# A change to a kernel

A Trainium2 kernel in raw Bass. Each change is traced through the code before it is run; then its result is given, and at the end why.

## The inputs

The reference program's inputs, by name, type and shape:

~~~text
x: float32 [6250, 256]
src: int32 [100000]
dst: int32 [100000]
edge_weight: float32 [100000]
L0_mix_W_qk: float32 [2, 256, 256]
L0_mix_b_qk: float32 [2, 256]
L0_mix_W_v: float32 [256, 256]
L0_mix_b_v: float32 [256]
L0_mix_gamma: float32 [256]
L0_mix_beta: float32 [256]
L0_ffn_gamma: float32 [256]
L0_ffn_beta: float32 [256]
L0_ffn_Wr: float32 [256, 8]
L0_ffn_br: float32 [8]
L0_ffn_W1: float32 [8, 256, 512]
L0_ffn_b1: float32 [8, 512]
L0_ffn_W2: float32 [8, 512, 256]
L0_ffn_b2: float32 [8, 256]
~~~

## The kernel

This version passes the check below. Parts that the changes do not touch are left out, as marked.

~~~python
from contextlib import ExitStack
import concourse.bass as bass
from concourse import mybir
F32 = mybir.dt.float32
BF16 = mybir.dt.bfloat16
I32 = mybir.dt.int32
U32 = mybir.dt.uint32
ALU = mybir.AluOpType
ACT = mybir.ActivationFunctionType
AX_X = mybir.AxisListType.X
P = 128
PI = 3.141592653589793
# ... lines 13 to 16 left out
def gnn_layer(nc, x, src, dst, edge_weight, W_qk, b_qk, W_v, b_v, bn_gamma, bn_beta,
              gamma, beta, Wr, br, W1, b1, W2, b2, out):
    N, D = x.shape
    NE = src.shape[0]
    NX, _, H = W1.shape
    KB = D // P
    NT = (N + P - 1) // P
    FULL = N // P
    TAIL = N - FULL * P
# ... lines 26 to 32 left out
    G = 4
    NOROW = 512.0
    LEVELS = 6
    NEWT = 2 * LEVELS
    FB = 4
    GRP = 4 * P
    STRIDE = N + P + 22
# ... lines 40 to 45 stand in the diff
    ctx = ExitStack()
    with ctx:
        def sb(name, shape, dt=F32):
            return ctx.enter_context(nc.sbuf_tensor(name, shape, dt))
        def sem(name):
            return ctx.enter_context(nc.semaphore(name))
# ... lines 52 to 57 left out
        send_d = dram("send_d", [(NX + 1) * STRIDE, DM])
# ... lines 59 to 82 left out
        x2_all = x_all
        xnT = R2[:, :].rearrange("p (k n) -> p k n", k=KB)
# ... lines 85 to 90 left out
        PT = prep(KB, D)
        lam = prep(KB, D)
        stats = prep(NT, 6)
        w1s = R3[:, 0:NX * KB * H].rearrange("p (e k h) -> p e k h", e=NX, k=KB)
# ... lines 95 to 122 left out
        col0b = chunk(D, dt=BF16)
        soft = Carve(R4)
# ... lines 125 to 137 stand in the diff
        moe = Carve(R2)
        b2B = moe(NX, D)
        w1c = [moe(KB, H) for _ in range(2)]
# ... lines 141 to 147 left out
        ident = sb("ident", [P, P])
        identb = sb("identb", [P, P], BF16)
        tri = sb("tri", [P, P])
        trib = sb("trib", [P, P], BF16)
        ones = sb("ones", [P, P])
        onesb = sb("onesb", [P, P], BF16)
# ... lines 154 to 161 left out
        sought_in = sb("sought_in", [P, G])
# ... lines 163 to 180 stand in the diff
        run_m = sb("run_m", [P, KB])
# ... lines 182 to 192 left out
        poff = sb("poff", [P, 1])
# ... lines 194 to 201 stand in the diff
        topf = sb("topf", [P, 4, 8])
        oh = sb("oh", [P, 2 * 4, NX])
        slotf = sb("slotf", [P, 2 * 4])
        sel = sb("sel", [P, 2 * 4, NX])
        mskb = sb("mskb", [P, 5, NX], BF16)
        slot8 = sb("slot8", [P, 4, NX])
        base8 = sb("base8", [P, NX])
        reg8 = sb("reg8", [P, NX])
        slot_now = [sb(f"slot_now{b}", [P, 2 * 4], U32) for b in range(2)]
        tokens = sb("tokens", [P, 4])
        padf = sb("padf", [P, NX])
        padu = sb("padu", [P, NX], U32)
        topd = sb("topd", [P, NT])
# ... lines 215 to 220 left out
        second = sb("second", [P, 2])
# ... lines 222 to 231 stand in the diff
        for n in ("const consts edges wload xld0 xld1 xld2 xld3 xld4 xld5 xld_tail sines cnt_ready poff_ready counts_own dve act pool pe recs_out ends_in "
# ... lines 233 to 243 stand in the diff
        def chain(eng, s):
            n = [0]
            def link(ins):
                n[0] += 1
                ins.then_inc(s, 1)
                eng.wait_ge(s, n[0])
            link.n = n
            return link
        def at_least(eng, s, v):
            if not isinstance(v, int) or v > 0:
                eng.wait_ge(s, v)
        def settle(eng):
            eng.sem_inc(S["dve_settled"] if eng is nc.vector else S["pool_settled"], 1)
        def bcast_row(ap, n):
            return ap.rearrange("(a n) -> a n", a=1).broadcast_to([P, n])
        sub, v1, v2, v3, lim, isj, sg, twin, dj, tgt, oth, cs, co, csb, cob, single, lastw = [fld[:, i, :] for i in range(17)]
# ... lines 260 to 265 stand in the diff
        NG12 = FULL // 4
        xg_src = x[0:FULL * P, :].rearrange("(t p) d -> p t d", p=P)
        @block.sync
        def _(sp):
            for i, c in enumerate(range(0, FULL, 8)):
                sp.dma_start(x_all[:, c:c + 8, :], xg_src[:, c:c + 8, :]).then_inc(S[f"xld{i}"], 16)
            sp.dma_start(x_all[0:TAIL, FULL, :], x[FULL * P:N, :]).then_inc(S["xld_tail"], 16)
# ... lines 273 to 282 stand in the diff
            sp.dma_start(theta, edge_weight.rearrange("(p l) -> p l", p=EP)).then_inc(S["edges"], 16)
            with nc.allow_non_contiguous_dma(reason="one column of a small vector"):
                sp.dma_start(b1c[:, :, :].rearrange("p e c -> p (e c)"), b1.rearrange("e (c p) -> p (e c)", p=P)).then_inc(S["b1_loaded"], 16)
            sp.wait_ge(S["recs_out"], 1)
            sp.dma_start(incl_out, incl[:, :]).then_inc(S["reserve"], 16)
            with nc.allow_non_contiguous_dma(reason="four words per partition"):
                sp.dma_start(ends_d, incl.rearrange("p (c l) -> p c l", l=BL)[:, :, BL - 1]).then_inc(S["reserve"], 16)
            sp.wait_ge(S["sines"], 2)
            sp.dma_start(rec_d.rearrange("(p l) r -> p (l r)", p=EP), rec.rearrange("p l r -> p (l r)")).then_inc(S["reserve"], 16)
            sp.wait_ge(S["reserve"], 48)
            sp.wait_ge(S["xn_ready"], NG12 + 1)
            sp.dma_start(ends, ends_d.rearrange("a b -> (a b)").rearrange("(o n) -> o n", o=1).broadcast_to([P, NB])).then_inc(S["ends_in"], 16)
            sp.wait_ge(S["bn_ok"], 1)
            sp.wait_ge(S["recs_in"], 2 * 16 * G)
            sp.wait_ge(S["rows_in"], 3 * 16 * G)
            for e in range(NX):
                if e:
                    sp.wait_ge(S["w_loaded"], 32 * e)
                sp.dma_start(w1s[:, e], W1[e].rearrange("(k p) h -> p k h", p=P)).then_inc(S["w_loaded"], 16)
                sp.dma_start(w2s[:, e], W2[e].rearrange("(k p) d -> p k d", p=P)).then_inc(S["w_loaded"], 16)
            sp.wait_ge(S["consts"], 1)
# ... lines 304 to 325 stand in the diff
                r = sp.value_load(ttab[0:1, 1, bass.ds(i, 1)], min_val=0, max_val=(NX + 1) * STRIDE - P)
                sp.dma_start(xm[b], send_d[bass.ds(r, P), :]).then_inc(S[f"xm{b}"], 16)
# ... lines 328 to 330 left out
            with sp.Fori(1, pairs) as k:
                for b in range(2):
                    sp.wait_ge(S["xmT_psum"], k * 2 + (b - 1))
                    sp.wait_ge(S["dest_ready"], k * 2 + (b - 1))
# ... lines 335 to 352 left out
        def _(pool):
# ... lines 354 to 427 left out
            def gather_steps(k):
# ... lines 429 to 437 left out
                for g in range(G):
                    nc.gpsimd.indirect_dma_start(
                        out=recs[:, g, :], out_offset=None, in_=rec_d,
                        in_offset=bass.IndirectOffsetOnAxis(ap=idx[:, 1, g:g + 1], axis=0)).then_inc(S["recs_in"], 16)
# ... lines 442 to 489 left out
            pool.sem_inc(S["B_ready"], 1)
            with pool.Fori(0, n) as k:
# ... lines 492 to 509 stand in the diff
                    out=send_d, out_offset=bass.IndirectOffsetOnAxis(ap=padu[:, e:e + 1], axis=0),
                    in_=zrow[:, :], in_offset=None).then_inc(S["pads"], 16)
            def send_back(i, b, k):
                at_least(pool, S[f"ysc{b}"], k * 16)
                pool.wait_ge(S["dest_ready"], i + 1)
                nc.gpsimd.tensor_copy(dest_now[b][:, :], dest_u[:, bass.ds(i, 1)]).then_inc(S["dest_copied"], 1)
                pool.wait_ge(S["dest_copied"], i + 1)
# ... lines 517 to 521 left out
            pool.wait_ge(S["tiles_ready"], 1)
# ... lines 523 to 529 left out
        def _(act):
# ... lines 531 to 537 stand in the diff
                    last = nc.scalar.activation(junk[:, g, :], ends, ACT.Sign, bias=sought[:, g:g + 1], scale=-1.0,
# ... lines 539 to 553 left out
            def exps(q, W=GRP):
# ... lines 555 to 557 left out
                for kb in range(KB):
                    last = nc.scalar.activation(ex[:, kb, 0:W], bank[2 + kb][:, 0:W], ACT.Exp,
                                                bias=ebias[:, kb:kb + 1], accum_out=gsum[:, kb:kb + 1])
# ... lines 561 to 590 left out
            def better(k, lv):
                into = Yt if lv < LEVELS - 1 else Jt
# ... lines 593 to 623 left out
                better(k, 5)
# ... lines 625 to 666 stand in the diff
                act.wait_ge(S["xmT_psum"], i + 1)
                nc.scalar.activation(xmT[b], bank[b][:, 0:D], ACT.Copy).then_inc(S["xmT_done"], 1)
            def moe_gelu(i, b):
                e = act.value_load(ttab[0:1, 0, bass.ds(i, 1)], min_val=0, max_val=NX - 1)
                at_least(act, S["y_psum"], i)
                for c in range(H // P):
                    if c % 2 == 0:
                        act.wait_ge(S["h_psum"], i * 2 + (c // 2 + 1))
                    last = nc.scalar.activation(hT[b][:, c, :], bank[2 + 2 * b + c // 2][:, (c % 2) * P:(c % 2 + 1) * P], ACT.Gelu,
                                                bias=b1c[:, bass.ds(e, 1), c])
# ... lines 677 to 682 left out
            act.wait_ge(S["tiles_ready"], 1)
# ... lines 684 to 705 left out
        def _(dve):
            link = chain(dve, S["dve"])
            TT, TS, STT = nc.vector.tensor_tensor, nc.vector.tensor_scalar, nc.vector.scalar_tensor_tensor
# ... lines 709 to 719 left out
            link(nc.vector.bn_aggr(mv[0:TAIL, FULL, :], stats[0:TAIL, FULL, :]))
            dve.sem_inc(S["xstats_ok"], 1)
            nc.vector.memset(run_m[:, :], -1e30)
# ... lines 723 to 729 stand in the diff
            def norm_rows(q, b, W=GRP):
                nt, r = (W + P - 1) // P, W % P or P
                at_least(dve, S["mix_psum"], q - 2)
# ... lines 733 to 764 left out
            def weighted_sum(q):
                dve.wait_ge(S["mix_psum"], q + 1)
                for kb in range(KB):
                    last = STT(Pacc[:, kb, :], Pacc[:, kb, :], alpha2[:, kb:kb + 1], bank[6][:, kb * D:(kb + 1) * D],
                               ALU.mult, ALU.add)
# ... lines 770 to 775 stand in the diff
                    weighted_sum(q - 1)
                turned_exps(q, TAIL if const and q == NG12 else GRP)
                if not const or q + 2 <= NG12:
# ... lines 779 to 804 left out
            nc.vector.tensor_copy(n_groups_i[:, :], small[0:1, 1:2]).then_inc(S["ngroups"], 1)
# ... lines 806 to 812 left out
            for kb in range(KB):
                last = TS(Pacc[:, kb, :], Pacc[:, kb, :], rsum[:, kb:kb + 1], None, ALU.mult)
# ... lines 815 to 823 stand in the diff
            link(last)
            for kb in range(KB):
                last = nc.vector.bn_stats(stats[:, kb, :], lam[:, kb, :])
# ... lines 827 to 831 left out
            dve.sem_inc(S["lamstats_ok"], 1)
# ... lines 833 to 838 left out
            for kb in range(KB):
                last = TS(bn[:, kb, :], lam[:, kb, :], bnb_c[:, kb:kb + 1], None, ALU.add)
            link(last)
            dve.sem_inc(S["bn_ok"], 1)
# ... lines 843 to 848 stand in the diff
            n = dve.value_load(n_groups_i[0:1, 0:1], min_val=1, max_val=4 * NE)
# ... lines 850 to 963 left out
                apply_m(n, g)
# ... lines 965 to 1093 stand in the diff
            nc.vector.tensor_copy(padu[:, :], padf[:, :]).then_inc(S["pads_ready"], 1)
            tl(TT(ntile[:, 0, :], base8[:, :], reg8[:, :], ALU.subtract))
# ... lines 1096 to 1113 left out
            dve.sem_inc(S["tiles_ready"], 1)
            dve.wait_ge(S["wexp_done"], 1)
            tl(TS(w_a[:, :], wexp[:, :], 1.0, None, ALU.add))
            tl(nc.vector.reciprocal(w_a[:, :], w_a[:, :]))
# ... lines 1118 to 1123 stand in the diff
                dve.wait_ge(S[f"xm{b}"], uses * 16 + 16)
                TS(second[:, b:b + 1], xm[b][:, D + 1:D + 2], tacc[:, 0, bass.ds(i, 1)], -float(N), ALU.is_equal,
                   ALU.mult).then_inc(S["second_own"], 1)
                dve.wait_ge(S["second_own"], i + 1)
                TT(dest_u[:, bass.ds(i, 1)], second[:, b:b + 1], xm[b][:, D:D + 1], ALU.add).then_inc(S["dest_ready"], 1)
# ... lines 1129 to 1139 left out
            def moe_step(i, b, k, left=3):
                const = isinstance(i, int)
# ... lines 1142 to 1171 left out
        def _(pe):
            link = chain(pe, S["pe"])
            mm, tr = nc.tensor.matmul, nc.tensor.transpose
# ... lines 1175 to 1207 left out
            def mix_step(q, b):
                const = isinstance(q, int)
# ... lines 1210 to 1237 left out
            for db in range(KB):
# ... lines 1239 to 1244 stand in the diff
            n = pe.value_load(n_groups_i[0:1, 0:1], min_val=1, max_val=4 * NE)
# ... lines 1246 to 1251 left out
            def apply_v(k, g):
                pe.wait_ge(S["M_done"], k * G + (g + 1))
# ... lines 1254 to 1340 left out
                apply_m(n, g)
# ... lines 1342 to 1407 stand in the diff
                pe.wait_ge(S[f"xm{b}"], uses * 16 + 16)
                at_least(pe, S["xmT_done"], i - 1)
# ... lines 1410 to 1431 left out
            def moe_step(i, b, k, left=3):
                const = isinstance(i, int)
# ... lines 1434 to 1466 left out
~~~

## The check

Each version is built for the chip and then run in the instruction-level simulator with its race detector on. The run must end, and the outputs must be finite and agree with the reference within bounds. A version can fail by a data race, a semaphore race, a deadlock, NaN or inf, wrong values, a read of memory that it has not written, or a refusal by the build. The simulator fills memory that was never written with NaN and refuses most reads of bytes that still belong to an earlier tile.

## Change 1, to the kernel above

~~~diff
--- before.py
+++ after.py
@@ -40,6 +40,8 @@
     MT = (2 * N + P - 1) // P + NX
     MT += MT % 2
     DM = D + 2
+    DC = D + 2 * NX
+    NXF = 4
     LEAST = ((2 * N + P - 1) // P + 1) // 2
     SPARE = 1
     assert EP * EL == NE and EL % BL == 0 and TAIL and D == 2 * P and H % P == 0
@@ -125,13 +127,14 @@
         xng = [soft(4, D) for _ in range(3)]
         wk, wv, Pacc, wq, wqT, bn = [soft(KB, D) for _ in range(6)]
         bvB = soft(D)
-        addrow = Pacc[:, 0, :]
-        addhi = Pacc[:, 1, 0:P].bitcast(BF16)
+        soft.at = 7184 - KB * D
+        addrow = Pacc.rearrange("p k d -> p (k d)")[:, 0:DC]
+        addhi = Pacc.rearrange("p k d -> p (k d)")[:, DC:DC + DC // 2].bitcast(BF16)
+        turned0 = soft(KB, D)
         late = Carve(R4)
         xt = [late(4, D) for _ in range(2)]
-        stg = [late(KB, GRP) for _ in range(2)]
-        xf = [late(4, DM) for _ in range(2)]
-        xfT = late(KB, GRP)
+        xf = [late(4, DM) for _ in range(NXF)]
+        assert late.at <= 7184 - KB * D
         fin = Carve(R3)
         ya = [fin(4, D) for _ in range(FB)]
         yc = [fin(4, D) for _ in range(FB)]
@@ -163,18 +166,21 @@
         seen = sb("seen", [P, 2, G])
         found = sb("found", [P, 3, G])
         Mrot = sb("Mrot", [P, KB, D])
-        comb = sb("comb", [P, KB, D])
+        comb = sb("comb", [P, KB, DC])
         small = sb("small", [P, 16])
         bq_c = sb("bq_c", [P, KB])
         bk_c = sb("bk_c", [P, KB])
         bng_c = sb("bng_c", [P, KB])
         bnb_c = sb("bnb_c", [P, KB])
-        gamB = sb("gamB", [P, D])
-        betB = sb("betB", [P, D])
+        gam_c = sb("gam_c", [P, KB])
+        bet_c = sb("bet_c", [P, KB])
         wr_s = sb("wr_s", [P, KB, NX])
+        wrg = sb("wrg", [P, KB, NX])
+        add_c = sb("add_c", [P, KB])
+        stdv = sb("stdv", [P, NT])
         brB = sb("brB", [P, NX])
         b1c = sb("b1c", [P, NX, H // P])
-        addparts = sb("addparts", [96, D], BF16)
+        addparts = sb("addparts", [96, DC], BF16)
         mv = sb("mv", [P, NT, 2])
         rstd = sb("rstd", [P, NT])
         nmr = sb("nmr", [P, NT])
@@ -194,8 +200,9 @@
         st2 = sb("st2", [P, 4, 6])
         mv2 = sb("mv2", [P, 4, 2])
         dev = sb("dev", [P, 4])
-        scl = sb("scl", [P, 4])
-        shift = sb("shift", [P, 4])
+        scl = sb("scl", [P, 2, 4])
+        shift = sb("shift", [P, 2, 4])
+        raw = sb("raw", [P, 2, 4, NX])
         lg = sb("lg", [P, 4, NX])
         top = sb("top", [P, 4, 8])
         topi = sb("topi", [P, 4, 8], U32)
@@ -222,10 +229,12 @@
         dest_now = [sb(f"dest_now{b}", [P, 1], U32) for b in range(2)]
         pairs_i = sb("pairs_i", [1, 2], I32)
         ttab = sb("ttab", [1, 2, MT], I32)
-        bank = [ctx.enter_context(nc.psum_tensor(f"bank{i}", [P, 512], F32)) for i in range(8)]
+        twin_banks = [ctx.enter_context(nc.psum_tensor(f"banks{i}", [P, 1024], F32)) for i in range(4)]
+        bank = [twin_banks[i // 2][:, 512 * (i % 2):512 * (i % 2) + 512] for i in range(8)]
+        sums = [twin_banks[i][:, :].rearrange("p (t n) -> p t n", t=2)[:, :, 0:DC] for i in range(3)]
         o1 = [bank[h][:, 0:2 * P].rearrange("p (c n) -> p c n", c=2) for h in range(2)]
         o2 = [bank[2 + h][:, 0:2 * P].rearrange("p (c n) -> p c n", c=2) for h in range(2)]
-        gb = [bank[5 + h][:, :].rearrange("p (c n) -> p c n", c=2) for h in range(2)]
+        gb = [bank[5 + h].rearrange("p (c n) -> p c n", c=2) for h in range(2)]
         TB, apV, misc = bank[4], bank[5], bank[7]
         apM = [bank[6][:, 0:D], bank[5][:, D:2 * D]]
         S = {}
@@ -233,11 +242,11 @@
                   "xn_ready xT_psum xT_done keys_psum ebias_ready exp_done exT_psum exT_done "
                   "mix_psum mix_acc LT_psum o1_psum W_done o2_psum Y_done V_psum V_done M_psum M_done "
                   "blk_seen rows_in pos_seen recs_in sought_next found_own flds_own flds_ready TB_psum marks_ready Lready B_own B_ready GT_psum GT_done Rt_ready ST_ready Y_ready D_psum D_done "
-                  "reserve ngroups comb_pe comb_dve parts_own x2_psum stg_done x2_done "
-                  "std_need std_done scl_ready z_ready xf_ready xfT_psum xfT_done lg_psum msk_ready rank_psum slot_ready "
-                  "w_loaded bias_loaded pads_ready pads zeros_out tiles_ready sc00 sc01 sc02 sc03 sc10 sc11 sc12 sc13 xt0 xt1 xm0 xm1 dest_ready dest_copied "
+                  "reserve ngroups combT_ok comb_pe comb_dve parts_own setup_own wrg_ok x2_psum x2_done "
+                  "std_need std_done scl_ready z_ready msk_ready rank_psum slot_ready b1_psum "
+                  "w_loaded bias_loaded pads_ready pads zeros_out tiles_ready sc0 sc1 sc2 sc3 w1_scaled xt0 xt1 xm0 xm1 dest_ready dest_copied "
                   "xmT_psum xmT_done w1_own b1_loaded h_psum hT_done y_psum y_done ysc0 ysc1 "
-                  "back0 back1 back2 back3 out0 out1 out2 out3 sum_a fin_done wexp_need wexp_done x_own r_own t_own tail_own tokens_next second_own "
+                  "back0 back1 back2 back3 out0 out1 out2 out3 sum_a fin_done wexp_need wexp_done x_own r_own t_own second_own "
                   "scan_ok angles_ok xstats_ok pn_ok pT_ok lamstats_ok bn_ok chunk_init_ok dve_settled pool_settled idx_set empty_group swap_ready swapped").split():
             S[n] = sem("s_" + n)
         block = ctx.enter_context(nc.Block())
@@ -260,6 +269,8 @@
         posA, posB = pos[:, 0, :], pos[:, 1, :]
         c_t, c_o, c_cs, c_co, c_last = [cur[:, i, :] for i in range(5)]
         PERF = 7
+        def sent_by(q, b):
+            return sum(16 * 2 * (4 if j < NG12 else 1) for j in range(q) if j % NXF == b)
         def over_tiles(v, nt):
             return v.rearrange("p (a d) -> p a d", a=1).broadcast_to([v.shape[0], nt, v.shape[1]])
         THIRD = (FULL // 4 - 3) // 9
@@ -273,10 +284,10 @@
             for dstt, s in ((wq, W_qk[0]), (wk, W_qk[1]), (wv, W_v)):
                 sp.dma_start(dstt, s.rearrange("(k p) e -> p k e", p=P)).then_inc(S["wload"], 16)
             sp.dma_start(wr_s[:, :, :], Wr.rearrange("(k p) e -> p k e", p=P)).then_inc(S["wload"], 16)
-            for dstt, s in ((bq_c, b_qk[0]), (bk_c, b_qk[1]), (bng_c, bn_gamma), (bnb_c, bn_beta)):
+            for dstt, s in ((bq_c, b_qk[0]), (bk_c, b_qk[1]), (bng_c, bn_gamma), (bnb_c, bn_beta), (gam_c, gamma), (bet_c, beta)):
                 with nc.allow_non_contiguous_dma(reason="one column of a small vector"):
                     sp.dma_start(dstt[:, :], s.rearrange("(k p) -> p k", p=P)).then_inc(S["wload"], 16)
-            for dstt, s, n in ((bvB, b_v, D), (gamB, gamma, D), (betB, beta, D), (brB, br, NX)):
+            for dstt, s, n in ((bvB, b_v, D), (brB, br, NX)):
                 sp.dma_start(dstt[:, :], bcast_row(s, n)).then_inc(S["wload"], 16)
             sp.dma_start(i_raw, src.rearrange("(p l) -> p l", p=EP)).then_inc(S["edges"], 16)
             sp.dma_start(j_raw, dst.rearrange("(p l) -> p l", p=EP)).then_inc(S["edges"], 16)
@@ -304,22 +315,17 @@
             for t in range(SPARE):
                 r = NX * STRIDE + t * P
                 sp.dma_start(send_d[r:r + P, :], zrow[:, :]).then_inc(S["zeros_out"], 16)
-            def load_x(q, b):
-                sp.dma_start(xt[b], x[bass.ds(q * GRP, GRP), :].rearrange("(t p) d -> p t d", p=P)).then_inc(S[f"xt{b}"], 16)
-            for b in range(2):
-                load_x(b, b)
-            with sp.Fori(1, NG12 // 2) as k:
-                for b in range(2):
-                    sp.wait_ge(S["xf_ready"], k * 2 + (b - 1))
-                    load_x(k * 2 + b, b)
-            sp.wait_ge(S["xf_ready"], NG12 - 1)
+            for q in range(NG12):
+                if q > 1:
+                    sp.wait_ge(S["x2_done"], 2 * (q - 2) + 2)
+                sp.dma_start(xt[q % 2], x[q * GRP:(q + 1) * GRP, :].rearrange("(t p) d -> p t d", p=P)).then_inc(S[f"xt{q % 2}"], 16)
+            sp.wait_ge(S["x2_done"], 2 * (NG12 - 2) + 2)
             sp.dma_start(xt[0][0:TAIL, 0, :], x[FULL * P:N, :]).then_inc(S["xt0"], 16)
-            sp.wait_ge(S["x2_psum"], NG12 + 1)
+            sp.wait_ge(S["x2_psum"], 2 * NG12 + 1)
             sp.dma_start(b2B, b2.rearrange("e h -> (e h)").rearrange("(o n) -> o n", o=1).broadcast_to([P, NX * D]).rearrange("p (e h) -> p e h", e=NX)).then_inc(S["bias_loaded"], 16)
             sp.wait_ge(S["tiles_ready"], 1)
-            for b in range(2):
-                for t in range(4):
-                    sp.wait_ge(S[f"sc{b}{t}"], 32 * (NG12 // 2 + (b == 0 and t == 0)))
+            for b in range(NXF):
+                sp.wait_ge(S[f"sc{b}"], sent_by(NG12 + 1, b))
             sp.wait_ge(S["pads"], 16 * NX)
             sp.wait_ge(S["zeros_out"], 16 * SPARE)
             def load_tile(i, b):
@@ -492,18 +498,18 @@
                 fields(k + 1)
                 gather_steps(k + 2)
                 gather_blocks(k + 3)
-            def scatter(q, b, nt=4, rows_=P):
+            def scatter(q, nt=4, rows_=P):
+                b = q % NXF
+                pool.wait_ge(S["z_ready"], q + 1)
                 pool.wait_ge(S["slot_ready"], q + 1)
-                settle(pool)
                 for t in range(nt):
                     for c in range(2):
                         nc.gpsimd.indirect_dma_start(
-                            out=send_d, out_offset=bass.IndirectOffsetOnAxis(ap=slot_now[b][0:rows_, c * 4 + t:c * 4 + t + 1], axis=0),
-                            in_=xf[b][0:rows_, t, :], in_offset=None).then_inc(S[f"sc{b}{t}"], 16)
-            with pool.Fori(0, NG12 // 2) as k:
-                for b in range(2):
-                    scatter(k * 2 + b, b)
-            scatter(NG12, 0, 1, TAIL)
+                            out=send_d, out_offset=bass.IndirectOffsetOnAxis(ap=slot_now[q % 2][0:rows_, c * 4 + t:c * 4 + t + 1], axis=0),
+                            in_=xf[b][0:rows_, t, :], in_offset=None).then_inc(S[f"sc{b}"], 16)
+            for q in range(NG12):
+                scatter(q)
+            scatter(NG12, 1, TAIL)
             pool.wait_ge(S["pads_ready"], 1)
             for e in range(NX):
                 nc.gpsimd.indirect_dma_start(
@@ -531,7 +537,7 @@
             eps, eps_sq = small[:, 0:1], small[:, 12:13]
             act.wait_ge(S["xstats_ok"], 1)
             act.wait_ge(S["consts"], 1)
-            nc.scalar.activation(rstd[:, :], mv[:, :, 1], ACT.Sqrt, bias=eps).then_inc(S["act"], 1)
+            nc.scalar.activation(stdv[:, :], mv[:, :, 1], ACT.Sqrt, bias=eps).then_inc(S["act"], 1)
             def search(k, gs):
                 at_least(act, S["sought_next"], k)
                 for g in gs:
@@ -625,42 +631,27 @@
             moved_GT(n)
             for g in range(G):
                 apply_v(n, g)
-            def stage(q, b, W=GRP):
-                at_least(act, S["x2_psum"], q - 1)
-                nc.scalar.activation(stg[b][:, :, 0:W], xnT[:, :, bass.ds(q * GRP, W)], ACT.Copy).then_inc(S["stg_done"], 1)
             def norms(q):
                 act.wait_ge(S["std_need"], q + 1)
                 nc.scalar.activation(dev[:, :], mv2[:, :, 1], ACT.Sqrt, bias=eps_sq, scale=1.0 + EPS).then_inc(S["std_done"], 1)
-            def normed(q, b, nt=4, r=P):
+            def normed(q, nt=4, r=P):
                 act.wait_ge(S["scl_ready"], q + 1)
+                if q >= NXF:
+                    act.wait_ge(S[f"sc{q % NXF}"], sent_by(q, q % NXF))
                 for t in range(nt):
-                    last = nc.scalar.activation(xt[b][0:r, t, :], x2_all[0:r, bass.ds(q * 4 + t, 1), :].rearrange("p a d -> p (a d)"),
-                                                ACT.Identity, bias=shift[0:r, t:t + 1], scale=scl[0:r, t:t + 1])
+                    last = nc.scalar.activation(xf[q % NXF][0:r, t, 0:D], x2_all[0:r, q * 4 + t, :], ACT.Identity,
+                                                bias=shift[0:r, q % 2, t:t + 1], scale=scl[0:r, q % 2, t:t + 1])
                 last.then_inc(S["z_ready"], 1)
-            def turned_xf(q, W=GRP):
-                act.wait_ge(S["xfT_psum"], q + 1)
-                for kb in range(KB):
-                    last = nc.scalar.activation(xfT[:, kb, 0:W], bank[2 + kb][:, 0:W], ACT.Copy)
-                last.then_inc(S["xfT_done"], 1)
-            act.wait_ge(S["comb_dve"], 4)
-            stage(0, 0)
-            stage(1, 1)
-            norms(0)
-            normed(0, 0)
-            stage(2, 0)
-            def route_step(q, b):
-                const = isinstance(q, int)
-                turned_xf(q, GRP if not const or q < NG12 else TAIL)
-                if not const or q < NG12:
-                    norms(q + 1)
-                    normed(q + 1, 1 - b, *((1, TAIL) if const and q + 1 == NG12 else (4, P)))
-                if not const or q + 3 <= NG12:
-                    stage(q + 3, 1 - b, TAIL if const and q + 3 == NG12 else GRP)
-            with act.Fori(0, NG12 // 2 - 2) as k:
-                for b in range(2):
-                    route_step(k * 2 + b, b)
-            for q in range(NG12 - 4, NG12 + 1):
-                route_step(q, q % 2)
+            def scale_expert(e):
+                act.wait_ge(S["b1_psum"], e + 1)
+                for kb in range(KB):
+                    last = nc.scalar.activation(w1s[:, e, kb, :], w1s[:, e, kb, :], ACT.Copy, scale=gam_c[:, kb:kb + 1])
+                last.then_inc(S["w1_scaled"], 1)
+            for q in range(NG12 + 1):
+                norms(q)
+                normed(q, *((4, P) if q < NG12 else (1, TAIL)))
+                if 2 <= q < 2 + NX:
+                    scale_expert(q - 2)
             act.wait_ge(S["wexp_need"], 1)
             nc.scalar.activation(wexp[:, :], topd[:, :], ACT.Exp).then_inc(S["wexp_done"], 1)
             def moe_in(i, b):
@@ -723,7 +714,7 @@
             nc.vector.memset(ssum[:, :], 0.0)
             link(nc.vector.memset(Pacc, 0.0))
             dve.wait_ge(S["act"], 1)
-            link(nc.vector.reciprocal(rstd[:, :], rstd[:, :]))
+            link(nc.vector.reciprocal(rstd[:, :], stdv[:, :]))
             link(STT(nmr[:, :], mv[:, :, 0], -1.0, rstd[:, :], ALU.mult, ALU.mult))
             base = link.n[0]
             PERM = 5
@@ -770,6 +761,9 @@
                 last.then_inc(S["mix_acc"], 1)
             dve.wait_ge(S["consts"], 1)
             dve.wait_ge(S["wload"], 16 * 12)
+            for kb in range(KB):
+                last = TS(wrg[:, kb, :], wr_s[:, kb, :], gam_c[:, kb:kb + 1], None, ALU.mult)
+            last.then_inc(S["wrg_ok"], 1)
             def mix_step(q, b):
                 const = isinstance(q, int)
                 if not const or q > 0:
@@ -815,9 +809,9 @@
             link(last)
             dve.sem_inc(S["pn_ok"], 1)
             dve.wait_ge(S["pe"], 2)
-            link(nc.vector.tensor_copy(PT, bank[0][:, :].rearrange("p (a b) -> p a b", a=KB)))
+            link(nc.vector.tensor_copy(PT, bank[0].rearrange("p (a b) -> p a b", a=KB)))
             dve.sem_inc(S["pT_ok"], 1)
-            link(nc.vector.tensor_copy(wqT, bank[1][:, :].rearrange("p (a b) -> p a b", a=KB)))
+            link(nc.vector.tensor_copy(wqT, bank[1].rearrange("p (a b) -> p a b", a=KB)))
             dve.wait_ge(S["pe"], 3)
             for kb in range(KB):
                 last = TT(lam[:, kb, :], bank[2][:, kb * D:(kb + 1) * D], bvB[:, :], ALU.add)
@@ -843,6 +837,27 @@
             for kb in range(KB):
                 last = nc.vector.tensor_copy(Mrot[:, kb, kb * P:(kb + 1) * P], ident[:, :])
             link(last)
+            pl = chain(dve, S["parts_own"])
+            pl(nc.vector.memset(addrow[:, D + NX:DC], 0.0))
+            pl(nc.vector.memset(addparts[:, :], 0.0))
+            dve.wait_ge(S["pe"], 4)
+            pl(nc.vector.tensor_copy(add_c[:, :], bank[3][:, 2 * NX:2 * NX + KB]))
+            for kb in range(KB):
+                last = STT(comb[:, kb, D + NX:DC], bank[3][:, 0:NX], -1.0 / D, wrg[:, kb, :], ALU.mult, ALU.add)
+            pl(last)
+            dve.sem_inc(S["setup_own"], 1)
+            pl(TT(brB[:, :], bank[3][:, NX:2 * NX], brB[:, :], ALU.add))
+            nc.vector.tensor_copy(comb[:, :, 0:D], bank[0].rearrange("p (a b) -> p a b", a=KB))
+            pl(nc.vector.tensor_copy(turned0, bank[1].rearrange("p (a b) -> p a b", a=KB)))
+            pl(nc.vector.tensor_copy(addrow[:, 0:D], bank[2][:, 0:D]))
+            dve.wait_ge(S["pe"], 5)
+            pl(nc.vector.tensor_copy(addrow[:, D:D + NX], bank[7][:, 0:NX]))
+            for i in range(3):
+                part = addparts[32 * i:32 * i + 1, :]
+                pl(nc.vector.tensor_copy(addhi, addrow))
+                pl(nc.vector.tensor_copy(part, addhi[32 * i:32 * i + 1, :]))
+                if i < 2:
+                    pl(TT(addrow, addrow, addhi, ALU.subtract))
             dve.sem_inc(S["chunk_init_ok"], 1)
             dve.sem_inc(S["M_done"], 1)
             dve.wait_ge(S["empty_group"], 1)
@@ -965,129 +980,100 @@
             dve.wait_ge(S["recs_in"], n * (16 * G) + 2 * 16 * G)
             dve.wait_ge(S["rows_in"], n * (16 * G) + 3 * 16 * G)
             dve.wait_ge(S["Y_ready"], n + 1)
+            dve.wait_ge(S["M_done"], n * G + (G + 1))
+            TT(turned0, turned0, Mrot[:, :, :], ALU.add).then_inc(S["combT_ok"], 1)
             dve.wait_ge(S["comb_pe"], 1)
-            nc.vector.tensor_copy(comb[:, :, :], bank[0][:, :].rearrange("p (a b) -> p a b", a=KB)).then_inc(S["comb_dve"], 1)
-            nc.vector.tensor_copy(addrow, bank[2][:, 0:D]).then_inc(S["comb_dve"], 1)
-            dve.wait_ge(S["comb_dve"], 2)
-            pl = chain(dve, S["parts_own"])
-            pl(nc.vector.memset(addparts[:, :], 0.0))
-            for i in range(3):
-                part = addparts[32 * i:32 * i + 1, :]
-                pl(nc.vector.tensor_copy(addhi, addrow))
-                pl(nc.vector.tensor_copy(part, addhi[32 * i:32 * i + 1, :]))
-                if i < 2:
-                    pl(TT(addrow, addrow, addhi, ALU.subtract))
-            TT(comb[:, :, :], comb[:, :, :], bank[1][:, :].rearrange("p (a b) -> p a b", a=KB), ALU.add)\
-                .then_inc(S["comb_dve"], 1)
+            TT(comb[:, :, 0:D], comb[:, :, 0:D], bank[0].rearrange("p (a b) -> p a b", a=KB), ALU.add).then_inc(S["comb_dve"], 1)
+            dve.wait_ge(S["comb_pe"], 2)
+            nc.vector.tensor_copy(comb[:, :, D:D + NX], bank[3][:, 0:KB * NX].rearrange("p (a e) -> p a e", a=KB)).then_inc(S["comb_dve"], 1)
             nc.vector.memset(mskb[:, :, :], 0.0)
             nc.vector.memset(topd[:, :], 0.0)
             nc.vector.memset(mv2[:, :, :], 1.0)
-            nc.vector.tensor_copy(base8[:, :], reg8[:, :]).then_inc(S["comb_dve"], 1)
-            dve.wait_ge(S["comb_dve"], 4)
-            def own(s, q, per, i):
-                dve.wait_ge(S[s], q * per + i)
-                settle(dve)
-            def sum_rows(q, b, uses, nt=4, r=P):
-                dve.wait_ge(S["x2_psum"], q + 1)
-                dve.wait_ge(S[f"xt{b}"], uses * 16 + 16)
-                for h in range((nt + 1) // 2):
+            xl = chain(dve, S["x_own"])
+            xl(nc.vector.tensor_copy(base8[:, :], reg8[:, :]))
+            def sum_rows(q, nt=4, r=P):
+                b = q % 2
+                halves = range((nt + 1) // 2)
+                dve.wait_ge(S[f"xt{b}"], (q // 2) * 16 + 16)
+                for h in halves:
                     m = min(2, nt - 2 * h)
-                    last = TT(x2_all[0:r, bass.ds(q * 4 + 2 * h, m), :],
-                              bank[h][0:r, 0:m * D].rearrange("p (t d) -> p t d", t=m), xt[b][0:r, 2 * h:2 * h + m, :], ALU.add)
-                last.then_inc(S["x2_done"], 1)
-                dve.wait_ge(S["x2_done"], q + 1)
-                settle(dve)
+                    dve.wait_ge(S["x2_psum"], 2 * q + h + 1)
+                    ps = sums[(2 * q + h) % 3]
+                    TT(raw[0:r, b, 2 * h:2 * h + m, :], ps[0:r, 0:m, D + NX:DC],
+                       stdv[0:r, q * 4 + 2 * h:q * 4 + 2 * h + m].rearrange("p (t a) -> p t a", a=1).broadcast_to([r, m, NX]), ALU.mult)
+                    last = TT(x2_all[0:r, q * 4 + 2 * h:q * 4 + 2 * h + m, :], ps[0:r, 0:m, 0:D], xt[b][0:r, 2 * h:2 * h + m, :], ALU.add)
+                xl(last)
+                for h in halves:
+                    m = min(2, nt - 2 * h)
+                    TT(raw[0:r, b, 2 * h:2 * h + m, :], raw[0:r, b, 2 * h:2 * h + m, :], sums[(2 * q + h) % 3][0:r, 0:m, D:D + NX],
+                       ALU.add).then_inc(S["x2_done"], 1)
                 for t in range(nt):
-                    last = nc.vector.bn_stats(st2[0:r, t, :], x2_all[0:r, bass.ds(q * 4 + t, 1), :].rearrange("p a d -> p (a d)"))
-                last.then_inc(S["x_own"], 1)
-                own("x_own", q, 3, 1)
+                    last = nc.vector.bn_stats(st2[0:r, t, :], x2_all[0:r, q * 4 + t, :])
+                xl(last)
                 for t in range(nt):
                     last = nc.vector.bn_aggr(mv2[0:r, t, :], st2[0:r, t, :])
                 last.then_inc(S["std_need"], 1)
             def norm_scales(q):
                 dve.wait_ge(S["std_done"], q + 1)
-                nc.vector.reciprocal(scl[:, :], dev[:, :]).then_inc(S["x_own"], 1)
-                own("x_own", q, 3, 2)
-                STT(shift[:, :], mv2[:, :, 0], -1.0, scl[:, :], ALU.mult, ALU.mult).then_inc(S["scl_ready"], 1)
-            def norm_gain(q, b, nt=4, r=P):
-                if not isinstance(q, int) or q > 0:
-                    TS(tokens[:, :], tokens[:, :], float(GRP), None, ALU.add).then_inc(S["tokens_next"], 1)
-                dve.wait_ge(S["z_ready"], q + 1)
-                TT(xt[b][0:r, 0:nt, :], xt[b][0:r, 0:nt, :], over_tiles(gamB[0:r, :], nt), ALU.mult).then_inc(S["x_own"], 1)
-            def norm_out(q, b, uses, nt=4, r=P):
-                own("x_own", q, 3, 3)
-                at_least(dve, S["tokens_next"], q)
-                for t in range(nt):
-                    at_least(dve, S[f"sc{b}{t}"], uses * 32)
-                nc.vector.tensor_copy(xf[b][0:r, 0:nt, D], tokens[0:r, 0:nt])
-                TT(xf[b][0:r, 0:nt, 0:D], xt[b][0:r, 0:nt, :], over_tiles(betB[0:r, :], nt), ALU.add).then_inc(S["xf_ready"], 1)
-            def choose(q, b, nt=4, r=P):
-                dve.wait_ge(S["lg_psum"], q + 1)
-                TT(lg[0:r, 0:nt, :], bank[4][0:r, 0:nt * NX].rearrange("p (t e) -> p t e", t=nt), over_tiles(brB[0:r, :], nt),
-                   ALU.add).then_inc(S["r_own"], 1)
-                own("r_own", q, 8, 1)
+                if q > 1:
+                    dve.wait_ge(S["z_ready"], q - 1)
+                xl(nc.vector.reciprocal(scl[:, q % 2, :], dev[:, :]))
+                STT(shift[:, q % 2, :], mv2[:, :, 0], -1.0, scl[:, q % 2, :], ALU.mult, ALU.mult).then_inc(S["scl_ready"], 1)
+            def choose(q, nt=4, r=P):
+                b, v = q % NXF, raw[0:r, q % 2, 0:nt, :]
+                if nt < 4:
+                    xl(nc.vector.memset(mskb[:, :, :], 0.0))
+                xl(TT(lg[0:r, 0:nt, :], v, scl[0:r, q % 2, 0:nt].rearrange("p (t a) -> p t a", a=1).broadcast_to([r, nt, NX]), ALU.mult))
+                xl(TT(lg[0:r, 0:nt, :], lg[0:r, 0:nt, :], over_tiles(brB[0:r, :], nt), ALU.add))
                 for t in range(nt):
                     last = nc.vector.max(top[0:r, t, :], lg[0:r, t, :])
-                last.then_inc(S["r_own"], 1)
-                own("r_own", q, 8, 2)
+                xl(last)
                 for t in range(nt):
                     last = nc.vector.max_index(topi[0:r, t, :], top[0:r, t, :], lg[0:r, t, :])
-                last.then_inc(S["r_own"], 1)
-                own("r_own", q, 8, 3)
-                TT(topd[0:r, bass.ds(q * 4, nt)], top[0:r, 0:nt, 1], top[0:r, 0:nt, 0], ALU.subtract)
-                nc.vector.tensor_copy(topf[0:r, 0:nt, :], topi[0:r, 0:nt, :]).then_inc(S["r_own"], 1)
-                own("r_own", q, 8, 4)
+                xl(last)
+                TT(topd[0:r, q * 4:q * 4 + nt], top[0:r, 0:nt, 1], top[0:r, 0:nt, 0], ALU.subtract)
+                xl(nc.vector.tensor_copy(topf[0:r, 0:nt, :], topi[0:r, 0:nt, :]))
                 for c in range(2):
                     last = TT(oh[0:r, c * 4:c * 4 + nt, :], over_tiles(col0[0:r, 0:NX], nt),
                               topf[0:r, 0:nt, c:c + 1].broadcast_to([r, nt, NX]), ALU.is_equal)
-                last.then_inc(S["r_own"], 1)
-                own("r_own", q, 8, 5)
+                xl(last)
+                TT(mskb[0:r, 0:nt, :], oh[0:r, 0:nt, :], oh[0:r, 4:4 + nt, :], ALU.add).then_inc(S["msk_ready"], 1)
+                if q >= NXF:
+                    dve.wait_ge(S[f"sc{b}"], sent_by(q, b))
+                TS(xf[b][0:r, 0:nt, D], tokens[0:r, 0:nt], float(q * GRP), None, ALU.add)
                 nc.vector.tensor_copy(xf[b][0:r, 0:nt, D + 1], topf[0:r, 0:nt, 0])
-                TT(mskb[0:r, 0:nt, :], oh[0:r, 0:nt, :], oh[0:r, 4:4 + nt, :], ALU.add).then_inc(S["msk_ready"], 1)
-            def place_rows(q, b, nt=4, r=P):
+            def place_rows(q, nt=4, r=P):
                 dve.wait_ge(S["rank_psum"], q + 1)
-                TT(slot8[0:r, 0:nt, :], bank[5][0:r, 0:nt * NX].rearrange("p (t e) -> p t e", t=nt),
-                   over_tiles(base8[0:r, :], nt), ALU.add).then_inc(S["r_own"], 1)
-                own("r_own", q, 8, 6)
-                TT(base8[:, :], bank[5][:, 4 * NX:5 * NX], base8[:, :], ALU.add)
+                xl(TT(slot8[0:r, 0:nt, :], bank[6][0:r, 0:nt * NX].rearrange("p (t e) -> p t e", t=nt),
+                      over_tiles(base8[0:r, :], nt), ALU.add))
+                TT(base8[:, :], bank[6][:, 4 * NX:5 * NX], base8[:, :], ALU.add)
                 for c in range(2):
                     last = TT(sel[0:r, c * 4:c * 4 + nt, :], oh[0:r, c * 4:c * 4 + nt, :], slot8[0:r, 0:nt, :], ALU.mult)
-                last.then_inc(S["r_own"], 1)
-                own("r_own", q, 8, 7)
+                xl(last)
                 for c in range(2):
                     last = nc.vector.tensor_reduce(slotf[0:r, c * 4:c * 4 + nt], sel[0:r, c * 4:c * 4 + nt, :], AX_X, ALU.add)
-                last.then_inc(S["r_own"], 1)
-                own("r_own", q, 8, 8)
+                xl(last)
+                if q > 1:
+                    dve.wait_ge(S[f"sc{(q - 2) % NXF}"], sent_by(q - 1, (q - 2) % NXF))
                 for c in range(2):
-                    last = nc.vector.tensor_copy(slot_now[b][0:r, c * 4:c * 4 + nt], slotf[0:r, c * 4:c * 4 + nt])
+                    last = nc.vector.tensor_copy(slot_now[q % 2][0:r, c * 4:c * 4 + nt], slotf[0:r, c * 4:c * 4 + nt])
                 last.then_inc(S["slot_ready"], 1)
-            def group_step(q, b, uses):
-                n_ = (1, TAIL) if isinstance(q, int) and q + 1 == NG12 else (4, P)
-                m_ = (1, TAIL) if isinstance(q, int) and q == NG12 else (4, P)
-                more = not isinstance(q, int) or q < NG12
-                if more:
-                    sum_rows(q + 1, 1 - b, uses, *n_)
+            def group(q):
+                return (4, P) if q < NG12 else (1, TAIL)
+            sum_rows(0)
+            norm_scales(0)
+            for q in range(NG12 + 1):
+                if q < NG12:
+                    sum_rows(q + 1, *group(q + 1))
+                if q > 0:
+                    place_rows(q - 1, *group(q - 1))
+                if q < NG12:
                     norm_scales(q + 1)
-                if m_[0] < 4:
-                    nc.vector.memset(mskb[:, :, :], 0.0).then_inc(S["tail_own"], 1)
-                    dve.wait_ge(S["tail_own"], 1)
-                choose(q, b, *m_)
-                if more:
-                    norm_gain(q + 1, 1 - b, *n_)
-                place_rows(q, b, *m_)
-                if more:
-                    norm_out(q + 1, 1 - b, uses, *n_)
-            sum_rows(0, 0, 0)
-            norm_scales(0)
-            norm_gain(0, 0)
-            norm_out(0, 0, 0)
-            for q in range(2):
-                group_step(q, q % 2, (q + 1) // 2)
-            with dve.Fori(1, NG12 // 2 - 1) as k:
-                for b in range(2):
-                    group_step(k * 2 + b, b, k + b)
-            for q in range(NG12 - 2, NG12 + 1):
-                group_step(q, q % 2, (q + 1) // 2)
+                choose(q, *group(q))
+            place_rows(NG12, *group(NG12))
+            dve.wait_ge(S["b1_psum"], NX)
+            dve.wait_ge(S["b1_loaded"], 16)
+            TT(b1c[:, :, :].rearrange("p e c -> p (e c)"), bank[7][:, 0:NX * (H // P)], b1c[:, :, :].rearrange("p e c -> p (e c)"), ALU.add)
             dve.sem_inc(S["wexp_need"], 1)
             tl = chain(dve, S["t_own"])
             tl(TS(padf[:, :], base8[:, :], prow[:, :], None, ALU.add))
@@ -1118,6 +1104,7 @@
             tl(TT(w_b[:, :], w_a[:, :], wexp[:, :], ALU.mult))
             dve.wait_ge(S["bias_loaded"], 16)
             dve.wait_ge(S["w_loaded"], 16 * 2 * NX)
+            dve.wait_ge(S["w1_scaled"], NX)
             def expert_of(i):
                 return dve.value_load(ttab[0:1, 0, bass.ds(i, 1)], min_val=0, max_val=NX - 1)
             def destinations(i, b, uses):
@@ -1239,6 +1226,33 @@
                 for kb in range(KB):
                     last = mm(bank[2][:, db * D:(db + 1) * D], PT[:, kb, db * P:(db + 1) * P], wv[:, kb, :],
                               start=(kb == 0), stop=(kb == KB - 1))
+            last.then_inc(S["pe"], 1)
+            pe.wait_ge(S["bn_ok"], 1)
+            pe.wait_ge(S["wrg_ok"], 1)
+            for kb in range(KB):
+                mm(bank[3][:, 0:NX], ones[:, :], wrg[:, kb, :], start=(kb == 0), stop=(kb == KB - 1))
+            for kb in range(KB):
+                mm(bank[3][:, NX:2 * NX], bet_c[:, kb:kb + 1].broadcast_to([P, P]), wr_s[:, kb, :], start=(kb == 0), stop=(kb == KB - 1))
+            for rb in range(KB):
+                for kb in range(KB):
+                    mm(bank[3][:, 2 * NX + rb:2 * NX + rb + 1], bn[:, kb, rb * P:(rb + 1) * P], bq_c[:, kb:kb + 1],
+                       start=(kb == 0), stop=(kb == KB - 1))
+            for ib in range(KB):
+                for kb in range(KB):
+                    mm(bank[0][:, ib * D:(ib + 1) * D], wqT[:, kb, ib * P:(ib + 1) * P], bn[:, kb, :],
+                       start=(kb == 0), stop=(kb == KB - 1))
+            for rb in range(KB):
+                for kb in range(KB):
+                    mm(bank[1][:, rb * D:(rb + 1) * D], bn[:, kb, rb * P:(rb + 1) * P], wqT[:, kb, :],
+                       start=(kb == 0), stop=(kb == KB - 1))
+            for kb in range(KB):
+                last = mm(bank[2][:, 0:D], bq_c[:, kb:kb + 1].broadcast_to([P, P]), bn[:, kb, :],
+                          start=(kb == 0), stop=(kb == KB - 1))
+            last.then_inc(S["pe"], 1)
+            pe.wait_ge(S["setup_own"], 1)
+            for a in range(KB):
+                last = mm(bank[7][:, 0:NX], add_c[:, a:a + 1].broadcast_to([P, P]), comb[:, a, D + NX:DC],
+                          start=(a == 0), stop=(a == KB - 1))
             last.then_inc(S["pe"], 1)
             pe.wait_ge(S["chunk_init_ok"], 1)
             pe.wait_ge(S["empty_group"], 1)
@@ -1342,66 +1356,55 @@
             pe.wait_ge(S["M_done"], n * G + (G + 1))
             for a in range(KB):
                 for b in range(KB):
-                    tr(bank[0][:, b * D + a * P:b * D + (a + 1) * P], Mrot[:, a, b * P:(b + 1) * P], ident[:, :])
+                    last = tr(bank[0][:, b * D + a * P:b * D + (a + 1) * P], Mrot[:, a, b * P:(b + 1) * P], ident[:, :])
+            last.then_inc(S["comb_pe"], 1)
+            pe.wait_ge(S["combT_ok"], 1)
             for ib in range(KB):
-                for kb in range(KB):
-                    mm(bank[1][:, ib * D:(ib + 1) * D], wqT[:, kb, ib * P:(ib + 1) * P], bn[:, kb, :],
-                       start=(kb == 0), stop=(kb == KB - 1))
-            for kb in range(KB):
-                last = mm(bank[2][:, 0:D], bq_c[:, kb:kb + 1].broadcast_to([P, P]), bn[:, kb, :],
-                          start=(kb == 0), stop=(kb == KB - 1))
+                for a in range(KB):
+                    last = mm(bank[3][:, ib * NX:(ib + 1) * NX], turned0[:, a, ib * P:(ib + 1) * P], comb[:, a, D + NX:DC],
+                              start=(a == 0), stop=(a == KB - 1))
             last.then_inc(S["comb_pe"], 1)
-            pe.wait_ge(S["comb_dve"], 4)
-            def sum_pe(q, b, nt=4, r=P, halves=(0, 1)):
-                for h in halves:
-                    if h == 0:
-                        pe.wait_ge(S["stg_done"], q + 1)
-                        at_least(pe, S["x2_done"], q)
-                    m = min(2, nt - 2 * h)
-                    if m <= 0:
-                        continue
-                    mm(bank[h][0:r, 0:m * D].rearrange("p (t d) -> p t d", t=m), onesb[0:96, 0:r], over_tiles(addparts[:, :], m),
-                       start=True, stop=False)
-                    for t in range(2 * h, 2 * h + m):
-                        for kb in range(KB):
-                            last = mm(bank[h][0:r, (t % 2) * D:(t % 2 + 1) * D], stg[b][:, kb, t * P:t * P + r], comb[:, kb, :],
-                                      start=False, stop=(kb == KB - 1 and t == 2 * h + m - 1))
-                    if t == nt - 1:
-                        last.then_inc(S["x2_psum"], 1)
-            def router_pe(q, b, nt=4, r=P):
-                pe.wait_ge(S["xf_ready"], q + 1)
-                for kb in range(KB):
-                    for t in range(nt):
-                        last = tr(bank[2 + kb][:, t * P:t * P + r], xf[b][0:r, t, kb * P:(kb + 1) * P], ident[0:r, 0:r])
-                last.then_inc(S["xfT_psum"], 1)
-                pe.wait_ge(S["xfT_done"], q + 1)
-                for t in range(nt):
+            pe.wait_ge(S["comb_dve"], 2)
+            def sum_pe(q, h, nt=4, r=P):
+                j = 2 * q + h
+                if j > 2:
+                    pe.wait_ge(S["x2_done"], j - 2)
+                for t in range(2 * h, min(2 * h + 2, nt)):
+                    into = sums[j % 3][0:r, t % 2, :]
+                    mm(into, onesb[0:96, 0:r], addparts[:, :], start=True, stop=False)
                     for kb in range(KB):
-                        last = mm(bank[4][0:r, t * NX:(t + 1) * NX], xfT[:, kb, t * P:t * P + r], wr_s[:, kb, :],
-                                  start=(kb == 0), stop=(kb == KB - 1))
-                last.then_inc(S["lg_psum"], 1)
+                        at = q * GRP + t * P
+                        last = mm(into, xnT[:, kb, at:at + r], comb[:, kb, :], start=False, stop=(kb == KB - 1))
+                last.then_inc(S["x2_psum"], 1)
             def rank_pe(q):
                 pe.wait_ge(S["msk_ready"], q + 1)
-                mm(bank[5][:, 0:5 * NX], trib[:, :], mskb[:, :, :].rearrange("p t e -> p (t e)"), start=True, stop=False)
+                mm(bank[6][:, 0:5 * NX], trib[:, :], mskb[:, :, :].rearrange("p t e -> p (t e)"), start=True, stop=False)
                 for t in range(4):
-                    last = mm(bank[5][:, (t + 1) * NX:5 * NX].rearrange("p (t e) -> p t e", e=NX), onesb[:, :],
+                    last = mm(bank[6][:, (t + 1) * NX:5 * NX].rearrange("p (t e) -> p t e", e=NX), onesb[:, :],
                               mskb[:, t:t + 1, :].broadcast_to([P, 4 - t, NX]), start=False, stop=(t == 3))
                 last.then_inc(S["rank_psum"], 1)
+            def bias_through(e):
+                pe.wait_ge(S["w_loaded"], 32 * (e + 1))
+                for c in range(H // P):
+                    for kb in range(KB):
+                        last = mm(bank[7][:, e * (H // P) + c:e * (H // P) + c + 1], w1s[:, e, kb, c * P:(c + 1) * P],
+                                  bet_c[:, kb:kb + 1], start=(kb == 0), stop=(kb == KB - 1))
+                last.then_inc(S["b1_psum"], 1)
             sum_pe(0, 0)
+            sum_pe(0, 1)
+            sum_pe(1, 0)
             sum_pe(1, 1)
-            with pe.Fori(0, NG12 // 2 - 1) as k:
-                for b in range(2):
-                    router_pe(k * 2 + b, b)
-                    sum_pe(k * 2 + (b + 2), b, halves=(0,))
-                    rank_pe(k * 2 + b)
-                    sum_pe(k * 2 + (b + 2), b, halves=(1,))
-            for q in range(NG12 - 2, NG12 + 1):
-                router_pe(q, q % 2, *((4, P) if q < NG12 else (1, TAIL)))
-                if q + 2 == NG12:
-                    sum_pe(NG12, 0, 1, TAIL)
+            for q in range(NG12 + 1):
+                if q + 2 <= NG12:
+                    sum_pe(q + 2, 0, *((4, P) if q + 2 < NG12 else (1, TAIL)))
+                if q < NX:
+                    bias_through(q)
+                if q + 2 < NG12:
+                    sum_pe(q + 2, 1)
                 rank_pe(q)
             pe.wait_ge(S["tiles_ready"], 1)
             pe.wait_ge(S["w_loaded"], 16 * 2 * NX)
+            pe.wait_ge(S["w1_scaled"], NX)
             def expert_of(i):
                 return pe.value_load(ttab[0:1, 0, bass.ds(i, 1)], min_val=0, max_val=NX - 1)
             def turn_x(i, b, uses):
~~~

### Trace

1. Hunks in order.
- Constants DC = D+2·NX and NXF = 4.
- R4 carving: addrow, addhi and turned0 in `soft`; four xf in `late`, with stg and xfT gone.
- comb and addparts widened; gam_c, bet_c, wrg, add_c, stdv new; gamB and betB gone.
- scl and shift by parity; raw new.
- PSUM as four two-bank tensors; `sums` over banks 0-5.
- Semaphores renamed; `sent_by` helper.
- SP: wload list, x loads, sc waits.
- Pool: scatter unrolled.
- ACT: stdv, normed into xf, scale_expert.
- DVE: wrg, setup copies, sum_rows/choose/place_rows.
- PE: setup matmuls, comb products, sum_pe, rank_pe on bank 6, bias_through on bank 7.

2. R4 layout, in words, D=256, KB=2. The removed `late` summed 2048+2048+2064+1024 = 7184. The new one is 2048+4·1032 = 6176, and the assert needs at most 6672. In the printed part of `soft`, xng 3072, six of 512 and bvB end at 6400; turned0 occupies 6672..7184, clear of all of it. With `top` eight wide filled by `max` over NX columns, NX=8 fits and DC=272. addrow is Pacc 0..272 and addhi is 272..408, inside 512.

3. Does a late buffer overwrite a live soft one? xf[1] (3080..4112) touches addrow and xf[3] (5144..6176) touches wqT, bn and bvB. addrow is last read in the `pl` chain. wqT and bn are last read before `pe` 5, which DVE awaits. normed(1) needs scl_ready 2, much later. Closed.

4. wload count. Before: 3+1+4+4 = 12. Now: 3+1+6+2 = 12, matching `dve.wait_ge(S["wload"], 16 * 12)`. wrg is computed after it. PE reads bet_c and wr_s after `wrg_ok`, so those DMAs are ordered too.

5. PE setup. After bn_ok, PE writes banks 3, 0, 1, 2. DVE read banks 0, 1 (PT, wqT) and 2 (lam) before bn_ok. Several start groups share bank 3, but each finishes before the next starts; the Trainium skill's PSUM page says start clears bits, not data, so earlier columns stay. `pe` goes 3 (lam), 4 (this set), 5 (bank 7). DVE waits 4, writes add_c and comb columns 264..272 under `pl`, and incs setup_own; PE then reads exactly those. DVE meanwhile writes comb 0:D, which shares no bytes with them. PE next waits chunk_init_ok, after DVE has read every one of these banks.

6. Algebra. wc = wrg − sum(wrg)/D has zero column sum. raw = stdv·(xn·wc) + (xn·comb + add)·wc. Since xn·stdv = x − mean and wc cancels the mean, this is x2·wc; times scl plus beta·Wr+br it is the logit. stdv is kept apart from rstd, so it survives. turned0 = bnᵀwqT is the transpose of comb, and bank 0 receives Mrotᵀ, so adding Mrot to turned0 is consistent. addrow 264..272 is zeroed and 256..264 comes from bank 7.

7. End of the edge phase. comb_pe 1 follows the transposes and comb_pe 2 follows the bank 3 products, behind combT_ok. DVE adds bank 0 into comb after 1 and copies bank 3 to columns 256..264 after 2. PE's second product reads only columns 264..272. PE waits comb_dve 2. Ordered.

8. sum_pe slots. j=2q+h uses two banks `sums[j%3]`; each tile writes 272·4 = 1088 bytes of one 2 KiB bank. j=3 waits x2_done 1, which is half 0's last read. In sum_rows the earlier reads of both halves complete at `xl(last)` before either x2_done increment. j=24 (tail, FULL=48 from six xld loads, so NG12=12) waits 22, where j=21 is the 22nd. Total x2_psum = 25 = 2·12+1, the b2B wait, so R2 is free then.

9. Deadlock? At q=0 PE runs sum(2,0) needing x2_done 2 (sum_rows(0)), and sum(2,1) needing 3 from sum_rows(1), which needs x2_psum 4, already issued. rank(0) needs choose(0). At a middle q, DVE's sum_rows(q+1) needs j=2q+3 from PE's trip q−1, place_rows(q−1) needs the rank of trip q−1, and norm_scales(q+1) needs z_ready q, that is normed(q−1). ACT's scale_expert(q−2) needs b1_psum q−1 from PE trip q−2. PE waits on w_loaded, whose SP loop precedes the x loads. At q=12 PE only ranks and DVE has everything. No cycle.

10. xt: SP loads q after x2_done 2q−2, so sum_rows(q−2) has read xt. The tail waits 22. xt0 receives seven loads, and the tail wait is 6·16+16 = 112. Equal.

11. xf and scatter. ACT writes columns 0:D and DVE writes D and D+1: disjoint. For q=4 both wait sc0 ≥ 128, the eight DMAs of scatter(0). Can scatter(4) help meet it? It needs z_ready 5 and slot_ready 5, both later than the waits, so no. The DMA page warns of semaphores shared by transfers in flight; here every wait is for the full sum of those issued. slot_now: place_rows(12) waits sc2 ≥ 384 for j=2,6,10. SP's final sc0 is 416. Closed.

12. scl, shift, dev, mv2. norm_scales(q) waits z_ready q−1, so normed(q−2) is done with that parity. choose(q) reads parity q after norm_scales(q+1) wrote the other one. dev is read under `xl` before std_need rises again. The shift read of mv2 is separated from the next bn_aggr by `xl` waits. raw parity is similar.

13. mskb and bank 6. choose(q) writes mskb after place_rows(q−1) waited rank_psum q. The tail memset follows rank 11 as well. rank_pe(q) writes bank 6 after msk_ready q+1, issued after place_rows(q−1) read it. base8 is updated after slot8 completed. tokens plus q·512 gives the same ids as the running add.

14. Weights. bias_through(e) reads w1s[e] after w_loaded 32(e+1). ACT scales it in place after b1_psum e+1. DVE and PE wait w1_scaled 8 before the expert loop. b1c gets bank 7 after b1_psum 8 and b1_loaded 16; the `tl` waits complete it before tiles_ready, which ACT awaits. Who fills w1c is left out; DVE and PE, which define expert_of, are both covered.

15. Legality. Each DVE op has at most one PSUM input. The two-bank read in sum_rows is supported: the skill's advanced page says TRN2 can read multiple PSUM banks in one instruction. ACT Copy takes a [P,1] scale; ScalarE accepts pointer scales. Semaphores fall in number, and SBUF loses two 1 KiB rows against small growth. The removed `settle` calls only incremented a semaphore.

16. Weighing. No fault follows from the printed lines. The riskiest access is the reuse of `sums[j%3]` and xf[q%4]; the first is closed by `pe.wait_ge(S["x2_done"], j - 2)`, the second by the sent_by waits on ACT and DVE. What remains is left-out code reading w1s and fine-grained race detection on interleaved columns. The forecast is a pass.

Verdict before the run: it passes the check (chance of passing: 80 in 100).

### Result

The version passed the check. It also gave the right result on a Trainium2 chip.

## Why change 1 passed

A near version failed with a data race:

~~~text
PsumBankConflict: PSUM bank conflict (core 0): DVE READ(banks1) and the earlier PE WRITE(banks1) both use PSUM bank 2, partitions 0-31, and nothing orders them: the earlier instruction is PE instruction #380 and engine DVE is only synchronized with PE instructions through #378.
Prior Instruction I-4626 :  PE Matmult out=[dt.float32@banks1_set+256:[[1024, 128], [1, 8]]] in=[dt.float32@comb_set+536:[[544, 128], [1, 8]], dt.float32@add_c_set+1:[[2, 128], [0, 128]]] start_tensor_calc=False stop_tensor_calc=True tile_size=(128, 128) tile_position=(0, 0)  update:S[s_pe]++1
[cut]
~~~

From that version to this one:

~~~diff
--- before.py
+++ after.py
@@ -852,5 +852,5 @@
             pl(nc.vector.tensor_copy(addrow[:, 0:D], bank[2][:, 0:D]))
             dve.wait_ge(S["pe"], 5)
-            pl(nc.vector.tensor_copy(addrow[:, D:D + NX], bank[2][:, D:D + NX]))
+            pl(nc.vector.tensor_copy(addrow[:, D:D + NX], bank[7][:, 0:NX]))
             for i in range(3):
                 part = addparts[32 * i:32 * i + 1, :]
@@ -1073,4 +1073,5 @@
             place_rows(NG12, *group(NG12))
             dve.wait_ge(S["b1_psum"], NX)
+            dve.wait_ge(S["b1_loaded"], 16)
             TT(b1c[:, :, :].rearrange("p e c -> p (e c)"), bank[7][:, 0:NX * (H // P)], b1c[:, :, :].rearrange("p e c -> p (e c)"), ALU.add)
             dve.sem_inc(S["wexp_need"], 1)
@@ -1251,5 +1252,5 @@
             pe.wait_ge(S["setup_own"], 1)
             for a in range(KB):
-                last = mm(bank[2][:, D:D + NX], add_c[:, a:a + 1].broadcast_to([P, P]), comb[:, a, D + NX:DC],
+                last = mm(bank[7][:, 0:NX], add_c[:, a:a + 1].broadcast_to([P, P]), comb[:, a, D + NX:DC],
                           start=(a == 0), stop=(a == KB - 1))
             last.then_inc(S["pe"], 1)
~~~

The tight place is the setup overlap. After `pe` 4, DVE does `dve.sem_inc(S["setup_own"], 1)` and only afterwards copies banks 0, 1 and 2, the last by `pl(nc.vector.tensor_copy(addrow[:, 0:D], bank[2][:, 0:D]))`. That increment frees PE to issue the `add_c` product, so its output must avoid every bank DVE still reads. Here it writes `bank[7][:, 0:NX]`, and DVE's reads up to `dve.wait_ge(S["pe"], 5)` touch banks 3, 0, 1 and 2 only. The wait then orders DVE's own read of bank 7.

The near version wrote `bank[2][:, D:D + NX]`. The message's PE Matmult has output `banks1_set+256`, inputs `comb_set+536` (272 + 264, so a=1) and `add_c_set+1`, and updates `s_pe`: it is the second product, #380. DVE knew PE only through #378, the state after `pe` 4. The message does not name the DVE read's operand; it is likely the `addrow[:, 0:D]` copy, since the copy of columns D to D+NX follows the wait for 5.

Columns 0..256 and 256..264 are disjoint, yet the bank is one. The message and the Trainium skill's PSUM page state the same rule: accesses by two engines to one bank and quadrant need ordering. The near version on a chip: not run.

The trace in hindsight. Step 5 comes nearest to deciding it: it follows `pe` 3, 4, 5 and puts the product in bank 7, but it tests only SBUF bytes ("shares no bytes with them"). It never asks which banks DVE still reads after `setup_own`, namely 3, 0, 1 and 2, so the real risk is closed only in part. Step 16 names `sums[j%3]` and xf[q%4] as riskiest, while the near failure lay in the setup. Step 2's DC=272 was inferred from the width of `max`; the message's stride 544 = 2·272 confirms it. The pass and the correct chip result agree with steps 8 to 13. Earlier use of banks 3 and 7 and the filling of w1c rest on left-out lines.

To carry over. When a semaphore lets PE start a product while DVE is still evacuating earlier results, list the PSUM banks DVE reads after that increment and before a wait that covers the product, and check that the product writes none of them in the same quadrants; disjoint columns of one bank do not suffice.
